# Layer 0 mixture: per-token expert weights formed by one Vector instruction per tile and summed by the Scalar engine

A Trainium2 kernel in raw Bass, reviewed for correctness before it was run.

## The reference

~~~python
import numpy as np
import jax
import jax.numpy as jnp
def _softmax(x, axis=-1):
    return jax.nn.softmax(x, axis=axis)
def _gelu(x):
    return jax.nn.gelu(x, approximate=True)
def _silu(x):
    return jax.nn.silu(x)
def _sigmoid(x):
    return jax.nn.sigmoid(x)
def _layernorm(x, axis=-1, eps=1e-05):
    m = jnp.mean(x, axis=axis, keepdims=True)
    v = jnp.var(x, axis=axis, keepdims=True)
    return (x - m) / jnp.sqrt(v + eps)
def _scatter_add(tgt, idx, src, axis=0):
    return tgt.at[idx].add(src)
def _segment_sum(src, seg, n):
    return jax.ops.segment_sum(src, seg, n)
kernel_name = 'mk_seq_preln_d2_jaxref_r8_3889a9'
def setup_inputs(seed: int=0):
    np.random.seed(seed)
    _w = jnp.asarray
    def _L0_attn_setup():
        import jax, jax.numpy as jnp
        import numpy as np
        import math
        D_MODEL = 256
        NUM_HEAD = 16
        HEAD_DIM = D_MODEL // NUM_HEAD
        def _trunc_normal(key, shape, std):
            return jax.random.truncated_normal(key, -3.0, 3.0, shape, dtype=jnp.float32) * std
        key = jax.random.key(seed)
        kx, kp, ko = jax.random.split(key, 3)
        b, s = (4, 256)
        x = jax.random.normal(kx, (b, s, D_MODEL), dtype=jnp.float32)
        sigma_p = math.sqrt(2.0 / (D_MODEL + 3 * D_MODEL))
        w_project = _trunc_normal(kp, (3 * D_MODEL, D_MODEL), sigma_p)
        sigma_o = math.sqrt(2.0 / (D_MODEL + D_MODEL))
        w_out = _trunc_normal(ko, (D_MODEL, D_MODEL), sigma_o)
        return {'x': x, 'w_project': w_project, 'w_out': w_out}
    _L0_attn_in = _L0_attn_setup()
    def _L0_ffn_setup():
        import jax, jax.numpy as jnp
        import numpy as np
        TOP_K = 2
        key = jax.random.key(seed)
        k1, k2, k3, k4, k5 = jax.random.split(key, 5)
        B, S, H, O, E = (2, 128, 256, 256, 8)
        hidden_states = jax.random.normal(k1, (B, S, H), dtype=jnp.float32)
        router_w = jax.random.normal(k2, (O * E, H), dtype=jnp.float32) * 0.02
        router_b = jnp.zeros((O * E,), dtype=jnp.float32)
        expert_w = jax.random.normal(k3, (E, O, H), dtype=jnp.float32) * 0.02
        expert_b = jnp.zeros((E, O), dtype=jnp.float32)
        return {'hidden_states': hidden_states, 'router_w': router_w, 'router_b': router_b, 'expert_w': expert_w, 'expert_b': expert_b}
    _L0_ffn_in = _L0_ffn_setup()
    def _L1_attn_setup():
        import jax, jax.numpy as jnp
        import numpy as np
        NUM_HEADS = 16
        NUM_KV_HEADS = 4
        HEAD_DIM = 128
        HIDDEN = 256
        SEQ = 256
        BATCH = 2
        Q_PER_GROUP = NUM_HEADS // NUM_KV_HEADS
        GROUP_SIZE = (Q_PER_GROUP + 2) * HEAD_DIM
        TOTAL_PROJ = NUM_KV_HEADS * GROUP_SIZE
        key = jax.random.key(seed)
        k1, k2, k3 = jax.random.split(key, 3)
        x = jax.random.normal(k1, (SEQ, BATCH, HIDDEN), dtype=jnp.float32)
        w_qkv = jax.random.normal(k2, (TOTAL_PROJ, HIDDEN), dtype=jnp.float32) * 0.02
        w_proj = jax.random.normal(k3, (HIDDEN, NUM_HEADS * HEAD_DIM), dtype=jnp.float32) * 0.02
        return {'x': x, 'w_qkv': w_qkv, 'w_proj': w_proj}
    _L1_attn_in = _L1_attn_setup()
    def _L1_ffn_setup():
        import jax, jax.numpy as jnp
        import numpy as np
        BLOCK_SIZE = 32
        HIDDEN_SIZE = 256
        MLP_DIM = 2048
        NVFP4_LUT = jnp.array([0.0, 0.5, 1.0, 1.5, 2.0, 3.0, 4.0, 6.0, 0.0, -0.5, -1.0, -1.5, -2.0, -3.0, -4.0, -6.0], dtype=jnp.float32)
        def dequant_nvfp4(W_packed, scales, block=BLOCK_SIZE):
            N = W_packed.shape[0]
            low = W_packed & 15
            high = W_packed >> 4 & 15
            idx = jnp.stack([low, high], axis=-1).reshape(N, -1)
            vals = NVFP4_LUT[idx]
            K = vals.shape[1]
            vals = vals.reshape(N, K // block, block) * scales[:, :, None]
            return vals.reshape(N, K)
        key = jax.random.key(seed)
        ks = jax.random.split(key, 7)
        x = jax.random.normal(ks[0], (4, 32, HIDDEN_SIZE), dtype=jnp.float32)
        gate_W_packed = jax.random.randint(ks[1], (MLP_DIM, HIDDEN_SIZE // 2), 0, 32, dtype=jnp.int32)
        gate_scales = jax.random.uniform(ks[2], (MLP_DIM, HIDDEN_SIZE // BLOCK_SIZE), dtype=jnp.float32) * 0.1 + 0.001
        up_W_packed = jax.random.randint(ks[3], (MLP_DIM, HIDDEN_SIZE // 2), 0, 32, dtype=jnp.int32)
        up_scales = jax.random.uniform(ks[4], (MLP_DIM, HIDDEN_SIZE // BLOCK_SIZE), dtype=jnp.float32) * 0.1 + 0.001
        down_W_packed = jax.random.randint(ks[5], (HIDDEN_SIZE, MLP_DIM // 2), 0, 32, dtype=jnp.int32)
        down_scales = jax.random.uniform(ks[6], (HIDDEN_SIZE, MLP_DIM // BLOCK_SIZE), dtype=jnp.float32) * 0.1 + 0.001
        return {'x': x, 'gate_W_packed': gate_W_packed, 'gate_scales': gate_scales, 'up_W_packed': up_W_packed, 'up_scales': up_scales, 'down_W_packed': down_W_packed, 'down_scales': down_scales}
    _L1_ffn_in = _L1_ffn_setup()
    _d = {'L0_attn_x': _L0_attn_in['x'], 'L0_attn_w_project': _L0_attn_in['w_project'], 'L0_attn_w_out': _L0_attn_in['w_out'], 'L0_ffn_router_w': _L0_ffn_in['router_w'], 'L0_ffn_router_b': _L0_ffn_in['router_b'], 'L0_ffn_expert_w': _L0_ffn_in['expert_w'], 'L0_ffn_expert_b': _L0_ffn_in['expert_b'], 'L1_attn_w_qkv': _L1_attn_in['w_qkv'], 'L1_attn_w_proj': _L1_attn_in['w_proj'], 'L1_ffn_gate_W_packed': _L1_ffn_in['gate_W_packed'], 'L1_ffn_gate_scales': _L1_ffn_in['gate_scales'], 'L1_ffn_up_W_packed': _L1_ffn_in['up_W_packed'], 'L1_ffn_up_scales': _L1_ffn_in['up_scales'], 'L1_ffn_down_W_packed': _L1_ffn_in['down_W_packed'], 'L1_ffn_down_scales': _L1_ffn_in['down_scales']}
    _x0 = _d['L0_attn_x']
    _d['L0_attn_x'] = jax.random.normal(jax.random.fold_in(jax.random.key(seed), 1), (4, 512, 256), dtype=_x0.dtype)
    del _x0
    return _d
def reference(L0_attn_x, L0_attn_w_project, L0_attn_w_out, L0_ffn_router_w, L0_ffn_router_b, L0_ffn_expert_w, L0_ffn_expert_b, L1_attn_w_qkv, L1_attn_w_proj, L1_ffn_gate_W_packed, L1_ffn_gate_scales, L1_ffn_up_W_packed, L1_ffn_up_scales, L1_ffn_down_W_packed, L1_ffn_down_scales):
    def _L0_attn_ref(x, w_project, w_out):
        import jax, jax.numpy as jnp
        import numpy as np
        import math
        D_MODEL = 256
        NUM_HEAD = 16
        HEAD_DIM = D_MODEL // NUM_HEAD
        def _trunc_normal(key, shape, std):
            return jax.random.truncated_normal(key, -3.0, 3.0, shape, dtype=jnp.float32) * std
        b, s, d = x.shape
        qkv = jnp.einsum('bsd,od->bso', x, w_project)
        qkv = qkv.reshape(b, s, 3, NUM_HEAD, HEAD_DIM)
        qkv = jnp.transpose(qkv, (2, 0, 3, 1, 4))
        q, k, v = (qkv[0], qkv[1], qkv[2])
        att = jnp.einsum('bhqd,bhkd->bhqk', q, k) / math.sqrt(HEAD_DIM)
        causal = jnp.triu(jnp.ones((s, s), dtype=bool), k=1)
        att = jnp.where(causal[None, None, :, :], jnp.float32(-1000000000.0), att)
        att = jax.nn.softmax(att, axis=-1)
        out = jnp.einsum('bhqk,bhkd->bhqd', att, v)
        out = jnp.transpose(out, (0, 2, 1, 3)).reshape(b, s, d)
        return jnp.einsum('bsd,od->bso', out, w_out)
    def _L0_ffn_ref(hidden_states, router_w, router_b, expert_w, expert_b):
        import jax, jax.numpy as jnp
        import numpy as np
        TOP_K = 2
        B, S, H = hidden_states.shape
        E, O, _ = expert_w.shape
        T = B * S
        h = hidden_states.reshape(T, H)
        logits = (h @ router_w.T + router_b).reshape(T, O, E)
        probs = jax.nn.softmax(logits.astype(jnp.float32), axis=-1)
        w, sel = jax.lax.top_k(probs, TOP_K)
        w = w / jnp.sum(w, axis=-1, keepdims=True)
        w = w.astype(h.dtype)
        t_idx = jnp.arange(T)[:, None, None]
        c = jnp.zeros((T, E), dtype=h.dtype).at[t_idx, sel].add(w)
        expert_out = jnp.einsum('th,eoh->teo', h, expert_w) + expert_b[None, :, :]
        final = jnp.einsum('te,teo->to', c, expert_out)
        return final.reshape(B, S, O)
    def _L1_attn_ref(x, w_qkv, w_proj):
        import jax, jax.numpy as jnp
        import numpy as np
        NUM_HEADS = 16
        NUM_KV_HEADS = 4
        HEAD_DIM = 128
        HIDDEN = 256
        SEQ = 256
        BATCH = 2
        Q_PER_GROUP = NUM_HEADS // NUM_KV_HEADS
        GROUP_SIZE = (Q_PER_GROUP + 2) * HEAD_DIM
        TOTAL_PROJ = NUM_KV_HEADS * GROUP_SIZE
        s, b, _ = x.shape
        qkv = jnp.einsum('sbh,ph->sbp', x, w_qkv)
        qkv = qkv.reshape(s, b, NUM_KV_HEADS, GROUP_SIZE)
        q = qkv[..., :Q_PER_GROUP * HEAD_DIM].reshape(s, b, NUM_HEADS, HEAD_DIM)
        k = qkv[..., Q_PER_GROUP * HEAD_DIM:(Q_PER_GROUP + 1) * HEAD_DIM]
        v = qkv[..., (Q_PER_GROUP + 1) * HEAD_DIM:]
        q = q.transpose(1, 2, 0, 3)
        k = jnp.repeat(k.transpose(1, 2, 0, 3), Q_PER_GROUP, axis=1)
        v = jnp.repeat(v.transpose(1, 2, 0, 3), Q_PER_GROUP, axis=1)
        scale = 1.0 / jnp.sqrt(jnp.asarray(HEAD_DIM, dtype=x.dtype))
        scores = jnp.einsum('bhsd,bhtd->bhst', q, k) * scale
        attn = jax.nn.softmax(scores, axis=-1)
        out = jnp.einsum('bhst,bhtd->bhsd', attn, v)
        out = out.transpose(2, 0, 1, 3).reshape(s, b, NUM_HEADS * HEAD_DIM)
        return jnp.einsum('sbe,he->sbh', out, w_proj)
    def _L1_ffn_ref(x, gate_W_packed, gate_scales, up_W_packed, up_scales, down_W_packed, down_scales):
        import jax, jax.numpy as jnp
        import numpy as np
        BLOCK_SIZE = 32
        HIDDEN_SIZE = 256
        MLP_DIM = 2048
        NVFP4_LUT = jnp.array([0.0, 0.5, 1.0, 1.5, 2.0, 3.0, 4.0, 6.0, 0.0, -0.5, -1.0, -1.5, -2.0, -3.0, -4.0, -6.0], dtype=jnp.float32)
        def dequant_nvfp4(W_packed, scales, block=BLOCK_SIZE):
            N = W_packed.shape[0]
            low = W_packed & 15
            high = W_packed >> 4 & 15
            idx = jnp.stack([low, high], axis=-1).reshape(N, -1)
            vals = NVFP4_LUT[idx]
            K = vals.shape[1]
            vals = vals.reshape(N, K // block, block) * scales[:, :, None]
            return vals.reshape(N, K)
        B, S, H = x.shape
        xt = x.reshape(B * S, H)
        Wg = dequant_nvfp4(gate_W_packed, gate_scales)
        Wu = dequant_nvfp4(up_W_packed, up_scales)
        Wd = dequant_nvfp4(down_W_packed, down_scales)
        gate = jnp.einsum('th,nh->tn', xt, Wg)
        up = jnp.einsum('th,nh->tn', xt, Wu)
        gelu = jnp.tanh(0.7978845608028654 * (gate + 0.044715 * gate ** 3)) * gate * 0.5 + gate * 0.5
        inter = gelu * up
        out = jnp.einsum('tn,hn->th', inter, Wd)
        return out.reshape(B, S, H)
    x = L0_attn_x
    x = x + _L0_attn_ref(_layernorm(x, axis=-1), L0_attn_w_project, L0_attn_w_out)
    x = x + _L0_ffn_ref(_layernorm(x, axis=-1), L0_ffn_router_w, L0_ffn_router_b, L0_ffn_expert_w, L0_ffn_expert_b)
    x = x + _L1_attn_ref(_layernorm(x, axis=-1), L1_attn_w_qkv, L1_attn_w_proj)
    x = x + _L1_ffn_ref(_layernorm(x, axis=-1), L1_ffn_gate_W_packed, L1_ffn_gate_scales, L1_ffn_up_W_packed, L1_ffn_up_scales, L1_ffn_down_W_packed, L1_ffn_down_scales)
    return x
_drawn_inputs = setup_inputs
def setup_inputs(seed=0):
    import zlib
    import numpy as np
    out = dict(_drawn_inputs(seed))
    spreads = {'L0_ffn_router_b': (0.0, 0.1), 'L0_ffn_expert_b': (0.0, 0.1)}
    factors = {'L1_attn_w_qkv': 8.0, 'L1_attn_w_proj': 8.0}
    for name, (base, spread) in spreads.items():
        noise = np.random.default_rng([zlib.crc32(name.encode()), seed]).standard_normal(out[name].shape)
        drawn = base * np.exp(spread * noise) if base else spread * noise
        out[name] = jnp.asarray(drawn.astype(out[name].dtype))
    for name, factor in factors.items():
        out[name] = (out[name] * factor).astype(out[name].dtype)
    return out
~~~

## The kernel before

This version passed the check below.

Parts that the change does not touch are left out, as marked.

~~~python
from contextlib import ExitStack
from itertools import chain, islice
import numpy as np
import concourse.bass as bass
from concourse import mybir
F32 = mybir.dt.float32
F32R = mybir.dt.float32r
BF16 = mybir.dt.bfloat16
I32 = mybir.dt.int32
ALU = mybir.AluOpType
ACT = mybir.ActivationFunctionType
AX_X = mybir.AxisListType.X
P = 128
B = 4
S = 512
D = 256
KC = D // P
G = S // P
BANK = 512
EPS = 1e-5
class Store:
    def __init__(self, nc, stack):
        self.nc, self.stack = nc, stack
    def sb(self, name, shape, dt, side="left"):
        return self.stack.enter_context(self.nc.sbuf_tensor(name, shape, dt, side=side))
    def sem(self, name):
        return self.stack.enter_context(self.nc.semaphore(name))
# ... lines 28 to 46 left out
E = 8
EO = E * D
H1 = 16
KV = 4
HQ = H1 // KV
HD1 = 128
GROUP = (HQ + 2) * HD1
NW = KV * GROUP
FF = 2048
UC = 256
NC = FF // UC
DQ = 11
class Dequant:
# ... lines 60 to 76 left out
    def pieces(self, dve, n, parity, use, w_lo, w_hi):
# ... lines 78 to 87 left out
        return [made(k, ins) for k, ins in enumerate([
# ... lines 89 to 94 left out
            lambda: dve.scalar_tensor_tensor(mag, code, 6.0, mag, ALU.max, ALU.add),
            lambda: dve.scalar_tensor_tensor(mag, mag, -16.0, s, ALU.add, ALU.mult),
            lambda: dve.tensor_tensor(i32, i32, self.sign, ALU.bitwise_xor),
            lambda: dve.tensor_scalar(w_hi, mag, 0.5, None, ALU.mult),
            lambda: dve.scalar_tensor_tensor(w_lo, mag, 0.5, w_hi, ALU.mult, ALU.subtract),
        ])]
H0 = 16
HD0 = D // H0
HG = 4
NG = H0 // HG
HB = 32
STK = 4 * HD0
SHIFT = 96
NEG = -3.0e38
# ... lines 109 to 119 left out
PREPARE = [("xT", 0), ("xT", 1), ("qk", 0), ("qk", 1), ("qk", 2), ("qk", 3)]
START = PREPARE + max_work(0) + max_work(1)[:2] + [("turn", 0)] + max_work(1)[2:]
# ... lines 122 to 146 left out
def layer0_attention(nc, glob, A):
    X, ps, ident, identb = glob["X"], glob["ps"], glob["ident"], glob["identb"]
    passed_dve, passed_pool, passed_sp = glob["passed"]
    scratch_q, scratch_k = glob["scratch_q"], glob["scratch_k"]
    with ExitStack() as stack:
# ... lines 152 to 178 left out
        EQ = EO // B
# ... lines 180 to 186 left out
        NEXT = 9
        STACKED = 16 * 8
# ... lines 189 to 200 left out
        MAXB, STB, PVB, SELB = (0, 1), (2, 4), 6, 7
        BATCH_WORK = sum(map(len, bank_work(False, False)))
        def bank(n, width=BANK, off=0):
            return ps[:, n * BANK + off:n * BANK + off + width]
        ST_UNITS = [(0, (0, 1)), (0, (2, 3)), (1, (0, 1)), (1, (2, 3)), (2, (0, 1, 2, 3)), (3, (0, 1, 2, 3))]
# ... lines 206 to 215 left out
        LAST_WORK = len(START) - 2 + BATCH_WORK * (B - 1) + sum(map(len, bank_work(False, True)))
# ... lines 217 to 222 left out
        with nc.Block() as block:
# ... lines 224 to 291 left out
            def _(pool):
# ... lines 293 to 298 left out
                pool.wait_ge(const, 3)
                pool.affine_select(out=maskneg[:, :], in_=maskneg[:, :], compare_op=ALU.is_ge, fill=NEG, base=0,
                                   pattern=[[-1, P]], channel_multiplier=1).then_inc(const, 1)
                pool.affine_select(out=sel[:, :].rearrange("p (h r) -> p h r", r=HB),
# ... lines 303 to 305 left out
                def split_next(b):
                    def after(n, ins):
                        def piece():
                            if n is not None:
                                wait_alone(pool, s_next, NEXT * b + n, passed_pool)
                            ins().then_inc(s_next, 1)
                        return piece
                    r_hi, r_lo, e_hi, e_lo = (q[:, b] for q in quarters)
                    def first():
                        wait_alone(pool, load_next, 32 * b + 32, passed_pool)
                        pool.tensor_copy(r_hi, w_next[:, 0, :, :]).then_inc(s_next, 1)
                    def first_bias():
                        wait_alone(pool, load_b, 32 * b + 32, passed_pool)
                        if not (isinstance(b, int) and b == 0):
                            wait_alone(pool, s_b3, 96 * b, passed_pool)
                        pool.tensor_copy(b_part[:, 0, :], b_next[:, :]).then_inc(s_next, 1)
                    return [
                        first,
                        after(None, lambda: pool.tensor_copy(e_hi, w_next[:, 1, :, :])),
                        first_bias,
                        after(1, lambda: pool.tensor_tensor(r_lo, w_next[:, 0, :, :], r_hi.bitcast(F32), ALU.subtract)),
                        after(2, lambda: pool.tensor_tensor(e_lo, w_next[:, 1, :, :], e_hi, ALU.subtract)),
                        after(3, lambda: pool.tensor_tensor(b_next[:, :], b_next[:, :], b_part[:, 0, :], ALU.subtract)),
                        after(6, lambda: pool.tensor_copy(b_part[:, 1, :], b_next[:, :])),
                        after(7, lambda: pool.tensor_tensor(b_next[:, :], b_next[:, :], b_part[:, 1, :], ALU.subtract)),
                        after(8, lambda: pool.tensor_copy(b_part[:, 2, :], b_next[:, :])),
                    ]
                def root(b):
                    wait_alone(pool, s_mv, G * b + G, passed_pool)
                    pool.tensor_scalar(rstd[:, :], mv[:, :, 1], EPS, None, ALU.add).then_inc(s_rstd, 1)
                    wait_alone(pool, s_rstd, 2 * b + 1, passed_pool)
                    pool.tensor_tensor(rstd[:, :], rstd[:, :], half[:, :], ALU.pow).then_inc(s_rstd, 1)
                root(0)
# ... lines 339 to 344 left out
                def batch(b, first, last):
# ... lines 346 to 348 left out
                    for g in range(NG):
                        for u, (kt, heads) in enumerate(ST_UNITS):
                            wait_alone(pool, s_exp, 6 * (NG * b + g) + u + 1, passed_pool)
                            t = pt[kt][:, heads[0]:heads[-1] + 1, 0:P]
                            pool.affine_select(out=t, in_=t, compare_op=ALU.is_ge, fill=0.0, base=0,
                                               pattern=[[0, len(heads)], [1, P]],
                                               channel_multiplier=-1).then_inc(s_msk, 1)
# ... lines 356 to 478 left out
            def _(act):
                act.wait_ge(load, 16)
                act.activation(w_hi[:, :, :], w_f[:, :, :], ACT.Copy).then_inc(wsplit_hi, 1)
                act.wait_ge(const_v, 3)
                def take(b, n, parity, kind, arg):
                    if kind == "xT":
                        act.wait_ge(s_work, n + 1)
                        act.activation(xT_hi[:, arg, :], bank(MAXB[parity]), ACT.Copy).then_inc(s_xhi, 1)
                    if kind == "qk":
                        act.wait_ge(s_work, n + 1)
                        reach(act, s_scr, 64 * b)
                        act.activation(qk_hi[:, arg, :], bank(MAXB[parity]), ACT.Copy,
                                       scale=(HD0 ** -0.5 if arg < 2 else 1.0)).then_inc(s_qkhi, 1)
                for n, (kind, arg) in enumerate(START):
# ... lines 493 to 502 left out
                def batch(b, first, last):
                    for g, order, n, odd in schedule(b, first, last):
# ... lines 505 to 513 left out
                        reach(act, s_oT, t)
                        act.activation(o_raw[:, :], bank(PVB), ACT.Copy).then_inc(s_raw, 1)
                all_batches(act, batch)
            @block.vector
            def _(dve):
# ... lines 519 to 533 left out
                def normalised(b):
                    dve.wait_ge(s_rstd, 2 * b + 2)
                    for g in range(G):
                        dve.tensor_scalar(xn[:, g, :], X[:, b, g, :], mv[:, g, 0:1], rstd[:, g:g + 1],
                                          ALU.subtract, ALU.mult).then_inc(s_xn, 1)
                def take(b, n, parity, kind, arg, ahead, t_next=0):
                    src = bank(MAXB[parity])
# ... lines 541 to 543 left out
                    elif kind == "qk":
                        dve.wait_ge(s_qkhi, 4 * ahead + arg + 1)
                        reach(dve, s_scr, 64 * ahead)
                        ins = dve.scalar_tensor_tensor(qk_lo[:, arg, :], src, (HD0 ** -0.5 if arg < 2 else 1.0),
                                                       qk_hi[:, arg, :], ALU.mult, ALU.subtract)
                    elif kind == "v":
                        dve.wait_ge(s_work, n + 1)
                        ins = dve.tensor_copy(v[:, 2 * arg:2 * arg + 2, :, 0:HD0],
                                              src.rearrange("p (t h d) -> p t h d", t=2, d=HD0))
                    elif kind == "turn":
                        dve.wait_ge(s_work, n + 1)
                        reach(dve, s_shift, 32 * t_next)
                        dve.tensor_scalar(mt_hi[:, :], src[0:HG * G, 0:P], -1.0, None, ALU.mult).then_inc(s_mthi, 1)
                        dve.wait_ge(s_mthi, t_next + 1)
                        ins = dve.scalar_tensor_tensor(mt_lo[:, :], src[0:HG * G, 0:P], -1.0, mt_hi[:, :], ALU.mult,
                                                       ALU.subtract)
                    elif kind == "proj":
# ... lines 561 to 584 left out
                def normalise(t, g, q):
                    dve.wait_ge(s_den, t + 1)
                    dve.reciprocal(rec[:, P * q:P * (q + 1)], bank(SELB, P, P * q)).then_inc(s_rec, 1)
                    if q == G - 1:
                        dve.wait_ge(s_rec, G * (t + 1))
                        dve.tensor_tensor(oT[:, g, :], o_raw[:, :], rec[:, :], ALU.mult).then_inc(s_oT, 1)
                normalised(0)
                for n, (kind, arg) in enumerate(START):
# ... lines 593 to 611 left out
NU = EO // BANK
STEP = 1.5 * 2.0 ** -22
ZERO_STEP = 2.0 ** -100
# ... lines 615 to 621 left out
def layer0_mixture(nc, glob, A):
    X, ps, ident = glob["X"], glob["ps"], glob["ident"]
    passed_dve, passed_pool, _ = glob["passed"]
    with ExitStack() as stack:
        st = Store(nc, stack)
        rw_hi, rw_lo, ew_hi, ew_lo = (glob[n] for n in ("rw_hi", "rw_lo", "ew_hi", "ew_lo"))
        b3 = glob["stage"][0:4, :, :]
        q_next = st.sb("q_next", [P, KC, NW // B], F32)
        p_next = st.sb("p_next", [P, H1 // B, D], F32)
        wq_q = [w[:, :, :].rearrange("p c (q n) -> p q c n", q=B) for w in (glob["wq_hi"], glob["wq_lo"])]
        wp_q = [w[:, :, :].rearrange("p (q h) n -> p q h n", q=B) for w in (glob["wp_hi"], glob["wp_lo"])]
        ones4 = st.sb("ones4", [4, P], BF16)
        ties = st.sb("ties", [P, E, P], BF16)
        mag = st.sb("mag_logits", [P, E, D], BF16)
        stats = st.sb("stats1", [P, 4, 6], F32)
        mv = st.sb("mv1", [P, 4, 2], F32)
        rstd = st.sb("rstd1", [P, 4], F32)
        half = st.sb("half1", [P, 4], F32)
        xn = st.sb("xn1", [P, 4, D], F32)
        xr_hi = st.sb("xr_hi", [P, KC, S], F32R)
        xr_lo = st.sb("xr_lo", [P, KC, S], F32R)
        xf = st.sb("xf", [P, KC, S], F32)
        xb_hi = [st.sb(f"xb_hi{n}", [P, KC, P], BF16) for n in range(2)]
        xb_lo = [st.sb(f"xb_lo{n}", [P, KC, P], BF16) for n in range(2)]
        lg = [st.sb(f"lg{n}", [P, E, D], F32) for n in range(2)]
        far, wt = st.sb("far", [P, E, D], F32), st.sb("wt", [P, E, D], F32)
        s4, h4 = st.sb("s4", [P, 4, D], F32), st.sb("h4", [P, 4, D], F32)
        h2, a2, c2 = (st.sb(n, [P, 2, D], F32) for n in ("h2", "a2", "c2"))
        m1, n1, c1, m2, both, mid = (st.sb(n, [P, D], F32) for n in ("m1", "n1", "c1", "m2", "both", "mid"))
        cw = [st.sb(f"cw{n}", [P, E], F32) for n in range(2)]
        load_next, s_next, const = st.sem("load_next1"), st.sem("next1"), st.sem("const1")
        NEXT = 2
        s_next_hi = st.sem("next1_hi")
        s_stat, s_mv, s_rstd = st.sem("stat1"), st.sem("mv1s"), st.sem("rstd1s")
        s_xn, s_tp, s_xhi, s_xlo = st.sem("xn1s"), st.sem("tp1"), st.sem("xhi1"), st.sem("xlo1")
        s_xbhi, s_xblo = st.sem("xb1hi"), st.sem("xb1lo")
        s_rt, s_lg, s_top = st.sem("router"), st.sem("logits"), st.sem("topk")
        s_mid, s_far, s_wt, s_cw = st.sem("from_middle"), st.sem("from_second"), st.sem("sigmoids"), st.sem("token_weights")
        s_c, s_u = st.sem("summed"), st.sem("experts")
        s_abs, s_pert = st.sem("magnitudes"), st.sem("ties_broken")
        TOP = 12
        def bank(n, width=BANK, off=0):
            return ps[:, n * BANK + off:n * BANK + off + width]
        def over_experts(a, experts=E):
            return a[:, :].rearrange("p (o n) -> p o n", o=1).to_broadcast([P, experts, D])
        def all_batches(eng, batch):
            batch(0, True, False)
            with eng.Fori(1, B - 1) as b:
                batch(b, False, False)
            batch(B - 1, False, True)
        def tiles(b, last):
            for t in range(4):
                yield t, 4 * b + t, ((b, t + 1) if t < 3 else None if last else (b + 1, 0))
        with nc.Block() as block:
            @block.sync
            def _(sp):
                def batch(b, first, last):
                    reach(sp, s_next, NEXT * b)
                    sp.dma_start(q_next[:, :, :], A["w_qkv"].rearrange("(c p) (q n) -> q p c n", p=P, q=B)[b]
                                 ).then_inc(load_next, 16)
                    sp.dma_start(p_next[:, :, :], A["w_proj"].rearrange("(q h p) n -> q p h n", p=P, q=B)[b]
                                 ).then_inc(load_next, 16)
                all_batches(sp, batch)
            @block.gpsimd
            def _(pool):
                pool.memset(half[:, :], -0.5).then_inc(const, 1)
                pool.memset(ones4[:, :], 1.0).then_inc(const, 1)
                for e in range(E):
                    pool.tensor_scalar(ties[:, e, :], glob["identb"][:, :], tie_break(e), None, ALU.mult).then_inc(const, 1)
                def split_next(b, k):
                    wait_alone(pool, s_next_hi, 2 * b + k + 1, passed_pool)
                    w, (hi, lo) = ((q_next, wq_q), (p_next, wp_q))[k]
                    pool.tensor_tensor(lo[:, b], w[:, :, :], hi[:, b], ALU.subtract).then_inc(s_next, 1)
                def tile_low(n, t):
                    wait_alone(pool, s_xbhi, n + 1, passed_pool)
                    pool.tensor_tensor(xb_lo[t % 2][:, :, :], xf[:, :, P * t:P * (t + 1)], xb_hi[t % 2][:, :, :],
                                       ALU.subtract).then_inc(s_xblo, 1)
                def from_middle(n, t):
                    wait_alone(pool, s_top, TOP * n + TOP, passed_pool)
                    if not isinstance(n, int) or n:
                        wait_alone(pool, s_cw, E * n, passed_pool)
                    pool.tensor_tensor(wt[:, :, :], lg[t % 2][:, :, :], over_experts(mid), ALU.subtract).then_inc(s_mid, 1)
                rstd_ops(pool, mv, rstd, half, s_mv, s_rstd, 0, passed_pool)
                tile_low(0, 0)
                from_middle(0, 0)
                def batch(b, first, last):
                    for t, n, after in tiles(b, last):
                        if t == 1 and not last:
                            rstd_ops(pool, mv, rstd, half, s_mv, s_rstd, b + 1, passed_pool)
                        if after:
                            tile_low(n + 1, after[1])
                            from_middle(n + 1, after[1])
                        if t % 2:
                            split_next(b, t // 2)
                all_batches(pool, batch)
            @block.tensor
            def _(pe):
                pe.wait_ge(const, 2 + E)
                def products(out, x_hi, x_lo, w_hi, w_lo, cols, bias):
                    pe.matmul(out, ones4[:, :], bias, start=True, stop=False)
                    for c in range(KC):
                        pe.matmul(out, x_hi(c), w_hi[:, c, cols], start=False, stop=False)
                        pe.matmul(out, x_hi(c), w_lo[:, c, cols], start=False, stop=False)
                        mm = pe.matmul(out, x_lo(c), w_hi[:, c, cols], start=False, stop=(c == KC - 1))
                    return mm
                def x_transposed(b):
                    pe.wait_ge(s_xn, 4 * b + 4)
                    reach(pe, s_lg, NU * 4 * b)
                    for c in range(KC):
                        for t in range(4):
                            tr = pe.transpose(bank(c, P, P * t), xn[:, t, P * c:P * (c + 1)], ident[:, :])
                        tr.then_inc(s_tp, 1)
                def router(b, n, t):
                    if t == 0:
                        pe.wait_ge(s_xhi, 4 * b + 4)
                        pe.wait_ge(s_xlo, 2 * b + 2)
# ... lines 738 to 743 left out
                    for u in range(NU):
# ... lines 745 to 748 left out
                        mm.then_inc(s_pert, 1)
                def experts(n, t):
                    pe.wait_ge(s_xbhi, n + 1)
                    pe.wait_ge(s_xblo, n + 1)
                    for u in range(NU):
                        reach(pe, s_c, E * (n - 1) + 2 * (u + 1))
                        cols = slice(BANK * u, BANK * (u + 1))
                        products(bank(4 + u), lambda c: xb_hi[t % 2][:, c, :], lambda c: xb_lo[t % 2][:, c, :],
                                 ew_hi, ew_lo, cols, b3[:, 1, cols]).then_inc(s_u, 1)
                x_transposed(0)
                router(0, 0, 0)
                def batch(b, first, last):
                    for t, n, after in tiles(b, last):
                        if after:
                            router(after[0], n + 1, after[1])
                        if t == 2 and not last:
                            x_transposed(b + 1)
                        experts(n, t)
                all_batches(pe, batch)
            @block.scalar
            def _(act):
                def x_parts(b):
                    reach(act, s_xblo, 4 * b)
                    for c in range(KC):
                        act.wait_ge(s_tp, 2 * b + c + 1)
                        act.activation(xr_hi[:, c, :], bank(c), ACT.Copy).then_inc(s_xhi, 1)
                        act.activation(xf[:, c, :], bank(c), ACT.Copy).then_inc(s_xhi, 1)
                def tile_high(b, n, t):
                    act.wait_ge(s_xhi, 4 * b + 4)
                    reach(act, s_u, NU * (n - 1))
                    act.activation(xb_hi[t % 2][:, :, :], xf[:, :, P * t:P * (t + 1)], ACT.Copy).then_inc(s_xbhi, 1)
                def logits(n, t):
                    for u in range(NU):
                        act.wait_ge(s_rt, NU * n + u + 1)
                        act.activation(mag[:, 2 * u:2 * u + 2, :], bank(u).rearrange("p (e o) -> p e o", e=2),
                                       ACT.Abs).then_inc(s_abs, 1)
                    for u in range(NU):
                        act.wait_ge(s_pert, NU * n + u + 1)
                        if u == 0:
                            reach(act, s_mid, n - 1)
                            reach(act, s_far, n - 1)
                        act.activation(lg[t % 2][:, 2 * u:2 * u + 2, :],
                                       bank(u).rearrange("p (e o) -> p e o", e=2), ACT.Copy).then_inc(s_lg, 1)
                def sigmoids(n):
                    act.wait_ge(s_mid, n + 1)
                    act.activation(wt[:, :, :], wt[:, :, :], ACT.Sigmoid, scale=2.0).then_inc(s_wt, 1)
                x_parts(0)
                tile_high(0, 0, 0)
                logits(0, 0)
                sigmoids(0)
                def batch(b, first, last):
                    for t, n, after in tiles(b, last):
                        if after:
                            tile_high(after[0], n + 1, after[1])
                            logits(n + 1, after[1])
                        if t == 2 and not last:
                            x_parts(b + 1)
                        if after:
                            sigmoids(n + 1)
                        if t == 0:
                            act.wait_ge(load_next, 32 * b + 32)
                            act.activation(wq_q[0][:, b], q_next[:, :, :], ACT.Copy).then_inc(s_next_hi, 1)
                            act.activation(wp_q[0][:, b], p_next[:, :, :], ACT.Copy).then_inc(s_next_hi, 1)
                all_batches(act, batch)
            @block.vector
            def _(dve):
                dve.wait_ge(const, 2)
                def statistics(b):
                    for j in range(4):
                        dve.bn_stats(stats[:, j, :], X[:, b, j, :]).then_inc(s_stat, 1)
                    for j in range(4):
                        wait_alone(dve, s_stat, 4 * b + j + 1, passed_dve)
                        dve.bn_aggr(mv[:, j, :], stats[:, j, :]).then_inc(s_mv, 1)
                def normalised(b):
                    dve.wait_ge(s_rstd, 2 * b + 2)
                    for j in range(4):
                        dve.tensor_scalar(xn[:, j, :], X[:, b, j, :], mv[:, j, 0:1], rstd[:, j:j + 1],
                                          ALU.subtract, ALU.mult).then_inc(s_xn, 1)
                def x_low(b):
                    for c in range(KC):
                        dve.wait_ge(s_xhi, 4 * b + 2 * c + 2)
                        dve.tensor_tensor(xr_lo[:, c, :], xf[:, c, :], xr_hi[:, c, :].bitcast(F32), ALU.subtract).then_inc(s_xlo, 1)
                class Steps:
                    def __init__(self, sem, start):
                        self.sem, self.start, self.done = sem, start, 0
                    def free(self, ins):
                        self.done += 1
                        ins.then_inc(self.sem, 1)
                    def step(self, ins):
                        self.free(ins)
                        dve.wait_ge(self.sem, self.start + self.done)
                def two_greatest(n, t):
                    L = lg[t % 2]
                    do = Steps(s_top, TOP * n)
                    dve.wait_ge(s_lg, NU * n + NU)
                    do.free(dve.tensor_tensor(h4[:, :, :], L[:, 0:4, :], L[:, 4:8, :], ALU.max))
                    do.step(dve.tensor_tensor(s4[:, :, :], L[:, 0:4, :], L[:, 4:8, :], ALU.min))
                    do.free(dve.tensor_tensor(h2[:, :, :], h4[:, 0:2, :], h4[:, 2:4, :], ALU.max))
                    do.free(dve.tensor_tensor(c2[:, :, :], s4[:, 0:2, :], s4[:, 2:4, :], ALU.max))
                    do.step(dve.tensor_tensor(a2[:, :, :], h4[:, 0:2, :], h4[:, 2:4, :], ALU.min))
                    do.free(dve.tensor_tensor(a2[:, :, :], a2[:, :, :], c2[:, :, :], ALU.max))
                    do.free(dve.tensor_tensor(m1[:, :], h2[:, 0, :], h2[:, 1, :], ALU.max))
                    do.step(dve.tensor_tensor(n1[:, :], h2[:, 0, :], h2[:, 1, :], ALU.min))
                    do.step(dve.tensor_tensor(c1[:, :], a2[:, 0, :], a2[:, 1, :], ALU.max))
                    do.step(dve.tensor_tensor(m2[:, :], n1[:, :], c1[:, :], ALU.max))
                    do.step(dve.tensor_tensor(both[:, :], m1[:, :], m2[:, :], ALU.add))
                    if not isinstance(n, int) or n:
                        dve.wait_ge(s_mid, n)
                    do.free(dve.tensor_scalar(mid[:, :], both[:, :], 0.5, None, ALU.mult))
                    assert do.done == TOP
                def from_second(n, t):
                    dve.tensor_tensor(far[:, :, :], lg[t % 2][:, :, :], over_experts(m2), ALU.subtract).then_inc(s_far, 1)
                def token_weights(n, t):
                    dve.wait_ge(s_far, n + 1)
                    dve.wait_ge(s_wt, n + 1)
                    for e in range(E):
                        dve.scalar_tensor_tensor(wt[:, e, :], far[:, e, :], 0.0, wt[:, e, :], ALU.is_ge, ALU.mult,
                                                 accum_out=cw[t % 2][:, e:e + 1]).then_inc(s_cw, 1)
                def weigh(b, n, t):
                    c_t = cw[t % 2]
                    dve.wait_ge(s_cw, E * n + E)
                    x = X[:, b, t, :]
                    for u in range(NU):
                        dve.wait_ge(s_u, NU * n + u + 1)
                        for e in (0, 1):
                            dve.scalar_tensor_tensor(x, bank(4 + u, D, D * e), c_t[:, 2 * u + e:2 * u + e + 1], x,
                                                     ALU.mult, ALU.add).then_inc(s_c, 1)
                            dve.wait_ge(s_c, E * n + 2 * u + e + 1)
                statistics(0)
                normalised(0)
                x_low(0)
                two_greatest(0, 0)
                from_second(0, 0)
                token_weights(0, 0)
                def batch(b, first, last):
                    for t, n, after in tiles(b, last):
                        if t == 1 and not last:
                            statistics(b + 1)
                        if t == 2 and not last:
                            normalised(b + 1)
                        if after:
                            two_greatest(n + 1, after[1])
                        if t == 2 and not last:
                            x_low(b + 1)
                        weigh(b, n, t)
                        if after:
                            from_second(n + 1, after[1])
                            token_weights(n + 1, after[1])
                all_batches(dve, batch)
T8 = 32
OC = 4
NB = S // P
SCALE1 = HD1 ** -0.5
def layer1_attention(nc, glob, A):
    X, ps, ident = glob["X"], glob["ps"], glob["ident"]
    passed_dve, passed_pool, passed_sp = glob["passed"]
    with ExitStack() as stack:
        st = Store(nc, stack)
# ... lines 907 to 926 left out
        UNITS = [(name, k) for k in range(NC // G) for name in ("gate", "up")]
# ... lines 928 to 944 left out
        NM = KV * (HQ + 1)
        SMA, SMB = 4, 7
        TURNED, MASKED, MAXED, SHIFTED = 1, 2, 3, SMA
# ... lines 948 to 956 left out
        QK = NM // NB
        with nc.Block() as block:
# ... lines 959 to 968 left out
            def _(pool):
                pool.memset(half[:, :], -0.5).then_inc(const, 1)
                pool.memset(mask[:, :], -1.0e30).then_inc(const, 1)
                for m in range(P // 8):
                    pool.wait_ge(const, 2 + m)
                    mk = mask[:, :].rearrange("p (b q) -> p b q", q=8)
                    pool.affine_select(out=mk, in_=mk, compare_op=ALU.not_equal, fill=0.0, base=-8 * m,
                                       pattern=[[0, 4], [-1, 8]], channel_multiplier=1).then_inc(const, 1)
                rstd_ops(pool, mv, rstd, half, s_mv, s_rstd, 0, passed_pool)
                with pool.Fori(1, G) as g:
                    rstd_ops(pool, mv, rstd, half, s_mv, s_rstd, g, passed_pool)
            @block.tensor
            def _(pe):
# ... lines 982 to 1065 left out
            def _(act):
                def x_high(g):
                    for c in range(KC):
                        act.wait_ge(s_tp, 2 * g + c + 1)
                        act.activation(xT_hi[:, c, :].rearrange("p (o b q) -> p b o q", b=B, q=8),
                                       bank(4 + c).rearrange("p (b o q) -> p b o q", b=B, q=8),
                                       ACT.Copy).then_inc(s_xhi, 1)
                def queries_keys_high(g, tiles):
                    for m in tiles:
                        act.wait_ge(s_qk, NM * g + m + 1)
                        act.activation(qk_hi[:, m // (HQ + 1), m % (HQ + 1), :], bank(m % 2),
                                       ACT.Copy).then_inc(s_qkhi, 1)
                def value_rows(g):
                    for j in range(NB):
                        act.wait_ge(s_v, NB * g + j + 1)
                        act.activation(v[:, j, :, :], bank(4 + j).rearrange("p (k n) -> p k n", k=KV),
                                       ACT.Copy).then_inc(s_vev, 1)
                def exponentials(g, j):
                    n = NB * g + j
                    act.wait_ge(s_sma, SMA * n + SHIFTED)
                    act.activation(sc[j % 2][:, :, :], sc[j % 2][:, :, :], ACT.Exp, scale=SCALE1).then_inc(s_ex, 1)
                def outputs_hi(g, j, kv_heads):
                    n = NB * g + j
                    for k in kv_heads:
                        act.wait_ge(s_pv, KV * n + k + 1)
                        act.activation(o_tile(oT_hi, j, k), bank(4 + k).rearrange("p (n q) -> p n q", q=T8),
                                       ACT.Copy).then_inc(s_ohi, 1)
                x_high(0)
                queries_keys_high(0, range(NM))
# ... lines 1095 to 1108 left out
            def _(dve):
# ... lines 1110 to 1128 left out
                def softmax_b(g, j):
# ... lines 1130 to 1137 left out
                    dve.tensor_tensor(s[:, :, :], s[:, :, :],
                                      z[:, :].rearrange("p (h o) -> p h o", o=1).to_broadcast([P, H1, T8]),
                                      ALU.mult).then_inc(s_smb, 1)
                    yield
                    dve.wait_ge(s_smb, SMB * n + 3)
# ... lines 1143 to 1168 left out
                def normalised(g):
                    dve.wait_ge(s_rstd, 2 * g + 2)
                    for b in range(B):
                        dve.tensor_scalar(xn[:, b, :], X[:, b, g, :], mv[:, b, 0:1], rstd[:, b:b + 1],
                                          ALU.subtract, ALU.mult).then_inc(s_xn, 1)
                def x_low(g):
                    for c in range(KC):
# ... lines 1176 to 1213 left out
MT = FF // P
GELU_C = 0.7978845608028654
GELU_A = 0.044715
def layer1_mlp(nc, glob, A):
    X, ps, ident = glob["X"], glob["ps"], glob["ident"]
    passed_dve, passed_pool, passed_sp = glob["passed"]
    with ExitStack() as stack:
        st = Store(nc, stack)
# ... lines 1222 to 1244 left out
        PAIR = [m % 3 for m in range(MT - 2)] + [0, 2]
        XPAIR = PAIR[MT - 3]
# ... lines 1247 to 1251 left out
        with nc.Block() as block:
# ... lines 1253 to 1257 left out
            def _(pool):
                pool.memset(half[:, :], -0.5).then_inc(const, 1)
                rstd_ops(pool, mv, rstd, half, s_mv, s_rstd, 0, passed_pool)
                with pool.Fori(1, B) as b:
                    rstd_ops(pool, mv, rstd, half, s_mv, s_rstd, b, passed_pool)
            @block.tensor
            def _(pe):
# ... lines 1265 to 1317 left out
            def _(act):
                def x_high(b):
                    for c in range(2):
                        act.wait_ge(s_tp, 2 * b + c + 1)
                        act.activation(xT_hi[:, c, :], bank(2 * XPAIR + c), ACT.Copy).then_inc(s_xhi, 1)
                def square(n, m):
                    act.wait_ge(s_gu, 2 * n + 2)
# ... lines 1325 to 1330 left out
                def high(n, m):
                    act.wait_ge(s_it, n + 1)
                    reach(act, s_dn, n - 1)
                    act.activation(it_hi[m % 2][:, :], it[m % 2][:, :], ACT.Copy).then_inc(s_ihi, 1)
                x_high(0)
                def batch(b, first, last):
# ... lines 1337 to 1347 left out
            def _(dve):
# ... lines 1349 to 1354 left out
                def normalised(b):
                    dve.wait_ge(s_rstd, 2 * b + 2)
                    for t in range(4):
                        dve.tensor_scalar(xn[:, t, :], X[:, b, t, :], mv[:, t, 0:1], rstd[:, t:t + 1],
                                          ALU.subtract, ALU.mult).then_inc(s_xn, 1)
                def x_low(b):
                    for c in range(2):
                        dve.wait_ge(s_xhi, 2 * b + c + 1)
                        dve.tensor_tensor(xT_lo[:, c, :], bank(2 * XPAIR + c), xT_hi[:, c, :], ALU.subtract).then_inc(s_xlo, 1)
                def inner(n, m):
                    dve.wait_ge(s_sq, n + 1)
                    dve.scalar_tensor_tensor(g2[m % 2][:, :], g2[m % 2][:, :], 1.0, bank(2 * PAIR[m]),
                                             ALU.add, ALU.mult).then_inc(s_in, 1)
                def inter(n, m):
                    dve.wait_ge(s_th, n + 1)
                    dve.scalar_tensor_tensor(th[m % 2][:, :], th[m % 2][:, :], 1.0, bank(2 * PAIR[m]),
                                             ALU.add, ALU.mult).then_inc(s_gate, 1)
                    dve.wait_ge(s_gate, n + 1)
                    dve.scalar_tensor_tensor(it[m % 2][:, :], th[m % 2][:, :], 0.5, bank(2 * PAIR[m] + 1),
                                             ALU.mult, ALU.mult).then_inc(s_it, 1)
                def low(n, m):
                    dve.wait_ge(s_ihi, n + 1)
# ... lines 1377 to 1411 left out
def build(nc, A, out, phases=(1, 2, 3, 4)):
    with ExitStack() as stack:
        st = Store(nc, stack)
        X = st.sb("X", [P, B, G, D], F32)
        ident = st.sb("ident", [P, P], F32)
        identb = st.sb("identb", [P, P], BF16)
        ps = stack.enter_context(nc.psum_tensor("ps", [P, 8 * BANK], F32))
# ... lines 1419 to 1421 left out
        glob = {
# ... lines 1423 to 1427 left out
            "scratch_q": nc.dram_tensor("scratch_q", [2, D, S], BF16, kind="Internal").ap(),
            "scratch_k": nc.dram_tensor("scratch_k", [2, D, S], BF16, kind="Internal").ap(),
# ... lines 1430 to 1460 left out
def layouts(L0_attn_x, L0_attn_w_project, L0_attn_w_out, L0_ffn_router_w, L0_ffn_router_b, L0_ffn_expert_w,
            L0_ffn_expert_b, L1_attn_w_qkv, L1_attn_w_proj, L1_ffn_gate_W_packed, L1_ffn_gate_scales,
            L1_ffn_up_W_packed, L1_ffn_up_scales, L1_ffn_down_W_packed, L1_ffn_down_scales):
    E, O = L0_ffn_expert_b.shape
# ... lines 1465 to 1484 left out
def kernel(**inputs):
# ... lines 1486 to 1489 left out
    A = {name: nc.dram_tensor(f"in_{name}", a.shape, mybir.dt.from_np(a.dtype), kind="ExternalInput").ap()
         for name, a in arrays.items()}
    out = nc.dram_tensor("out", arrays["x"].shape, F32, kind="ExternalOutput").ap()
# ... lines 1493 to 1496 left out
~~~

## The change

The change takes work off the Vector engine in the mixture's top-two weighting. One `scalar_tensor_tensor` over all eight experts now masks the sigmoids into `far`. Eight ScalarE `ACT.Copy` activations with `accum_out` then sum each expert's 256 columns into `cw`. A new semaphore, `s_kept`, announces the masked tile to ScalarE and releases `wt` to the Pool engine, and `s_cw` now counts ScalarE's sums.

~~~diff
--- before.py
+++ after.py
@@ -656,9 +656,9 @@
         s_xn, s_tp, s_xhi, s_xlo = st.sem("xn1s"), st.sem("tp1"), st.sem("xhi1"), st.sem("xlo1")
         s_xbhi, s_xblo = st.sem("xb1hi"), st.sem("xb1lo")
         s_rt, s_lg, s_top = st.sem("router"), st.sem("logits"), st.sem("topk")
         s_mid, s_far, s_wt, s_cw = st.sem("from_middle"), st.sem("from_second"), st.sem("sigmoids"), st.sem("token_weights")
-        s_c, s_u = st.sem("summed"), st.sem("experts")
+        s_kept, s_c, s_u = st.sem("kept"), st.sem("summed"), st.sem("experts")
         s_abs, s_pert = st.sem("magnitudes"), st.sem("ties_broken")
         TOP = 12
         def bank(n, width=BANK, off=0):
             return ps[:, n * BANK + off:n * BANK + off + width]
@@ -698,9 +698,9 @@
                                        ALU.subtract).then_inc(s_xblo, 1)
                 def from_middle(n, t):
                     wait_alone(pool, s_top, TOP * n + TOP, passed_pool)
                     if not isinstance(n, int) or n:
-                        wait_alone(pool, s_cw, E * n, passed_pool)
+                        wait_alone(pool, s_kept, n, passed_pool)
                     pool.tensor_tensor(wt[:, :, :], lg[t % 2][:, :, :], over_experts(mid), ALU.subtract).then_inc(s_mid, 1)
                 rstd_ops(pool, mv, rstd, half, s_mv, s_rstd, 0, passed_pool)
                 tile_low(0, 0)
                 from_middle(0, 0)
@@ -791,12 +791,18 @@
                                        bank(u).rearrange("p (e o) -> p e o", e=2), ACT.Copy).then_inc(s_lg, 1)
                 def sigmoids(n):
                     act.wait_ge(s_mid, n + 1)
                     act.activation(wt[:, :, :], wt[:, :, :], ACT.Sigmoid, scale=2.0).then_inc(s_wt, 1)
+                def token_weights(n, t):
+                    act.wait_ge(s_kept, n + 1)
+                    for e in range(E):
+                        act.activation(far[:, e, :], far[:, e, :], ACT.Copy, accum_out=cw[t % 2][:, e:e + 1]
+                                       ).then_inc(s_cw, 1)
                 x_parts(0)
                 tile_high(0, 0, 0)
                 logits(0, 0)
                 sigmoids(0)
+                token_weights(0, 0)
                 def batch(b, first, last):
                     for t, n, after in tiles(b, last):
                         if after:
                             tile_high(after[0], n + 1, after[1])
@@ -804,8 +810,9 @@
                         if t == 2 and not last:
                             x_parts(b + 1)
                         if after:
                             sigmoids(n + 1)
+                            token_weights(n + 1, after[1])
                         if t == 0:
                             act.wait_ge(load_next, 32 * b + 32)
                             act.activation(wq_q[0][:, b], q_next[:, :, :], ACT.Copy).then_inc(s_next_hi, 1)
                             act.activation(wp_q[0][:, b], p_next[:, :, :], ACT.Copy).then_inc(s_next_hi, 1)
@@ -856,15 +863,15 @@
                         dve.wait_ge(s_mid, n)
                     do.free(dve.tensor_scalar(mid[:, :], both[:, :], 0.5, None, ALU.mult))
                     assert do.done == TOP
                 def from_second(n, t):
+                    reach(dve, s_cw, E * n)
                     dve.tensor_tensor(far[:, :, :], lg[t % 2][:, :, :], over_experts(m2), ALU.subtract).then_inc(s_far, 1)
                 def token_weights(n, t):
                     dve.wait_ge(s_far, n + 1)
                     dve.wait_ge(s_wt, n + 1)
-                    for e in range(E):
-                        dve.scalar_tensor_tensor(wt[:, e, :], far[:, e, :], 0.0, wt[:, e, :], ALU.is_ge, ALU.mult,
-                                                 accum_out=cw[t % 2][:, e:e + 1]).then_inc(s_cw, 1)
+                    dve.scalar_tensor_tensor(far[:, :, :], far[:, :, :], 0.0, wt[:, :, :], ALU.is_ge, ALU.mult
+                                             ).then_inc(s_kept, 1)
                 def weigh(b, n, t):
                     c_t = cw[t % 2]
                     dve.wait_ge(s_cw, E * n + E)
                     x = X[:, b, t, :]
~~~

## The check

The check is the build for the chip, then a run in the instruction-level simulator with its race detector on. The run must end, and the outputs must be finite and agree with the reference within bounds. The ways it can end:

A. it passes
B. a data race: two accesses to the same memory (SBUF, PSUM or DRAM) that nothing orders, a PSUM bank conflict among them
C. a semaphore race: a wait that different increments can meet, or an increment or clear that is not ordered with a wait and can change what the wait sees
D. deadlock or hang: instructions wait on each other for ever, whether the build finds the cycle, the simulator stops, or the run times out
E. NaN or inf turns up in an output or on the way
F. wrong values: finite, but they differ from the reference by more than the check allows
G. a read of memory that was never written or still holds another tile's data, or an access out of bounds
H. the build refuses the kernel: no space, an operand or instruction that the hardware rules do not allow, or a check of the builder such as low-precision accumulation
I. the chip stops the program with an error

## The review, before the run

Tiles are n = 0..15 (B = 4, four per batch) and E = 8. `s_kept` rises by 1 per tile, from DVE only. `s_cw` rises by 8 per tile, from ScalarE only. Final values are 16 and 128. `weigh(15)` waits for 8·15+8 = 128, so counts and waits agree. The peeled first batch, the `Fori` batches and the peeled last batch all use the same formulas in n.

**`far`** (riskiest, since it is a single buffer now touched by two engines).
- DVE writes it in `from_second(n)`, and `dve.wait_ge(s_far, n + 1)` orders the in-place mask after that.
- ScalarE starts after `act.wait_ge(s_kept, n + 1)` and rewrites each slice in place.
- The next `from_second(n+1)` runs `reach(dve, s_cw, E * n)` with its own n, so it waits for 8(n+1), meaning all eight copies of tile n. `weigh(n)` before it has already waited for that value.
- At n = 0 the target is 0. `reach` evidently skips non-positive targets, because PE already passes `E * (n - 1) + 2 * (u + 1)` at n = 0.

**`wt`.** Pool writes it, ScalarE applies the sigmoid in place, and DVE only reads it now.
- Pool's refill for tile n waits for `s_kept` ≥ n, so the mask of tile n-1 has completed.
- ScalarE no longer needs `wt` after the mask, so the earlier release is sound.
- Sigmoid(n-1) comes before that refill through `s_wt`, then DVE, then `s_kept`.

**`cw`.** ScalarE writes `cw[t % 2]` and DVE reads it after `dve.wait_ge(s_cw, E * n + E)`.
- The slot is rewritten at n+2, after `s_kept` ≥ n+3.
- That mask follows `weigh(n)` and `weigh(n+1)` in DVE order, and `weigh` waits on `s_c` after every instruction. No read is still in flight.

**`lg`, `mid`, `m2`.** Their guards (`s_mid`, `s_far`) are unchanged. `from_second(n)` is complete before the next `two_greatest` because the mask waits on `s_far`.

**Deadlock.** ScalarE now stalls in `token_weights(n+1)` until DVE has done `two_greatest(n+1)`, `weigh(n)`, `from_second(n+1)` and the mask.
- `two_greatest(n+1)` needs `logits(n+1)`, which ScalarE issued earlier.
- At t = 2, `x_low(b+1)` needs `x_parts(b+1)`, placed before `sigmoids(n+1)`.
- `weigh(n)` needs `s_cw` from the previous ScalarE trip and `experts(n)`. PE reaches that after `router(n+1)` and, at t = 2, `x_transposed(b+1)`. Those need logits copies ScalarE has already issued, and `xn` from `normalised(b+1)`, earlier on DVE.
- The mask needs `s_wt`, which ScalarE posts just before stalling. Pool's `from_middle(n+1)` needs `s_top` from `two_greatest(n+1)` and `s_kept` ≥ n+1.
- Pool's `split_next(b, 0)` at t = 1 waits for weight copies ScalarE makes at the end of t = 0. ScalarE's stall there depends on Pool's t = 0 work, not on that split.
- The prologue has the same order: sigmoid(0), mask(0), sums(0). The last tile has no `after`, and its sums were issued one trip earlier. No cycle found.

**Semaphore ordering.** Each counter has one incrementing engine that works in order, so no wait can be met by a different producer. The dynamic waits have the form of existing ones.

**Operands.** `far` and `wt` are contiguous F32 `[P, E, D]` starting at partition 0, so the two-input DVE instruction has no quadrant mismatch. In-place output uses identical addresses. No PSUM is touched, and one extra semaphore is the only allocation.

**Numerics.** The mask expression is unchanged. The sum is 256 fp32 values in either version. The Trainium skill's "ScalarE activation tables" page says the accumulator adds fp32 results along the free dimension.

**Least trust.** The place is `ACT.Copy` with `accum_out`, a form that no shown ScalarE line uses. It must start each sum afresh and signal only after `cw` is written. If it added onto `cw` instead, the first use would read unwritten bytes. The ordinary meaning of the operand is one fresh sum per instruction, as the replaced DVE form gave.

Chances: A 88%, B 3%, C 1%, D 2%, E 1%, F 2%, G 1%, H 2%, I 0%.

Forecast: A

## The result

The version passed the check. It also gave the right result on a Trainium2 chip.

## An earlier try

An earlier version of this change failed with a data race:

~~~text
RaceCondition: Single-core race (core 0)
WRITE(summed_away) without proper synchronization with prior op WRITE(summed_away) which is Activation instruction #152, but this WRITE is only synchronized with Activation instructions through #151.
Prior Instruction I-5140 : ACT Activation wait:S[kept]>=1 out=[dt.bfloat16@summed_away_set:[[256, 128], [1, 256]], dt.float32@cw0_set:[[8, 128], [1, 1]]] in=[dt.float32@far_set:[[2048, 128], [1, 256]], 0, 1, 0] func=ActivationFunctionType.Copy  update:S[token_weights]++1
Current Instruction I-5141 : ACT Activation out=[dt.bfloat16@summed_away_set:[[256, 128], [1, 256]], dt.float32@cw0_set+1:[[8, 128], [1, 1]]] in=[dt.float32@far_set+256:[[2048, 128], [1, 256]], 0, 1, 0] func=ActivationFunctionType.Copy  update:S[token_weights]++1
~~~

From that version to this one:

~~~diff
--- before.py
+++ after.py
@@ -643,19 +643,18 @@
         xf = st.sb("xf", [P, KC, S], F32)
         xb_hi = [st.sb(f"xb_hi{n}", [P, KC, P], BF16) for n in range(2)]
         xb_lo = [st.sb(f"xb_lo{n}", [P, KC, P], BF16) for n in range(2)]
         lg = [st.sb(f"lg{n}", [P, E, D], F32) for n in range(2)]
         far, wt = st.sb("far", [P, E, D], F32), st.sb("wt", [P, E, D], F32)
         s4, h4 = st.sb("s4", [P, 4, D], F32), st.sb("h4", [P, 4, D], F32)
         h2, a2, c2 = (st.sb(n, [P, 2, D], F32) for n in ("h2", "a2", "c2"))
         m1, n1, c1, m2, both, mid = (st.sb(n, [P, D], F32) for n in ("m1", "n1", "c1", "m2", "both", "mid"))
         cw = [st.sb(f"cw{n}", [P, E], F32) for n in range(2)]
-        summed = st.sb("summed_away", [P, D], BF16)
         load_next, s_next, const = st.sem("load_next1"), st.sem("next1"), st.sem("const1")
         NEXT = 2
         s_next_hi = st.sem("next1_hi")
         s_stat, s_mv, s_rstd = st.sem("stat1"), st.sem("mv1s"), st.sem("rstd1s")
         s_xn, s_tp, s_xhi, s_xlo = st.sem("xn1s"), st.sem("tp1"), st.sem("xhi1"), st.sem("xlo1")
         s_xbhi, s_xblo = st.sem("xb1hi"), st.sem("xb1lo")
         s_rt, s_lg, s_top = st.sem("router"), st.sem("logits"), st.sem("topk")
         s_mid, s_far, s_wt, s_cw = st.sem("from_middle"), st.sem("from_second"), st.sem("sigmoids"), st.sem("token_weights")
         s_kept, s_c, s_u = st.sem("kept"), st.sem("summed"), st.sem("experts")
@@ -790,19 +789,19 @@
                             reach(act, s_far, n - 1)
                         act.activation(lg[t % 2][:, 2 * u:2 * u + 2, :],
                                        bank(u).rearrange("p (e o) -> p e o", e=2), ACT.Copy).then_inc(s_lg, 1)
                 def sigmoids(n):
                     act.wait_ge(s_mid, n + 1)
                     act.activation(wt[:, :, :], wt[:, :, :], ACT.Sigmoid, scale=2.0).then_inc(s_wt, 1)
                 def token_weights(n, t):
                     act.wait_ge(s_kept, n + 1)
                     for e in range(E):
-                        act.activation(summed[:, :], far[:, e, :], ACT.Copy, accum_out=cw[t % 2][:, e:e + 1]
+                        act.activation(far[:, e, :], far[:, e, :], ACT.Copy, accum_out=cw[t % 2][:, e:e + 1]
                                        ).then_inc(s_cw, 1)
                 x_parts(0)
                 tile_high(0, 0, 0)
                 logits(0, 0)
                 sigmoids(0)
                 token_weights(0, 0)
                 def batch(b, first, last):
                     for t, n, after in tiles(b, last):
                         if after:
~~~

## Which parts matter

Each of these was run through the same check:

- the change without its part at lines 860 to 866 (from `dve.tensor_tensor(far[:, :, :], lg[t % 2][:, :, :], over_experts(m2), `) of the kernel before: deadlocked ("DeadlockException: Deadlock detected! / simulate(): machine quiescent with 45 timeline(s) still parked — deadlock: /   core 0 I-13304: parked on SemWait { wait: SyncWait { sync_type: semaphore, id: 143, ant_name: Some("next1"), wait_mode: sem_ge_reg, wait_value: None, wait_reg: Some("SP_tmp_3797") }, receive_overhead_ns: 0 }")

## Why

**Eight sums, back to back on ScalarE.** This is the place an earlier try decides. That version sent the copies to one scratch tile, `summed_away`, and failed: "WRITE(summed_away) without proper synchronization with prior op WRITE(summed_away)". Both instructions were ScalarE's and adjacent, with no wait between them. The detector counted the second as synchronized only through #151, while the earlier writer was #152. Place in the same queue was not taken as order between two writes of the same bytes.

The new line is `act.activation(far[:, e, :], far[:, e, :], ACT.Copy, accum_out=cw[t % 2][:, e:e + 1]`. Each of the eight instructions overwrites only its own 256-column slice, and that slice is its own input. The `cw` outputs are eight different columns. No two of the eight share bytes, so no wait between them is needed. A wait on `s_cw` after each sum into a shared scratch tile should also order them; that was not run.

**`far` across tiles.** For tile n, DVE writes `far`, waits for `s_far` ≥ n+1, masks in place and raises `s_kept`. ScalarE starts its copies after `act.wait_ge(s_kept, n + 1)`. The next `from_second(n+1)` asks for `s_cw` ≥ 8(n+1), so all eight copies of tile n are complete. `weigh(n)`, just before it on DVE, already waits for `E * n + E`, the same number. The added `reach` therefore repeats an order that exists. Removing only that line was not run.

**`wt`.** Its last reader for tile n-1 is the DVE mask. Pool's refill for tile n waits for `s_kept` ≥ n, which says that mask is done.

**`cw`.** Two buffers alternate. ScalarE rewrites tile n's buffer at tile n+2, after `s_kept` ≥ n+3. On DVE that mask follows `weigh(n)`, whose every instruction is waited for through `s_c`.

**Progress.** On ScalarE, `token_weights(n+1)` stands after `logits(n+1)`, after `x_parts(b+1)` when t = 2, and after `sigmoids(n+1)`. DVE's mask needs all of these. With the sums before the sigmoid, ScalarE would wait for `s_kept` while DVE's mask waited for `s_wt` from a later ScalarE instruction. That slip was not run.

**The part left out.** Without the DVE hunk, DVE raises `s_cw` itself and nothing raises `s_kept`.
- ScalarE parks in its prologue at `token_weights(0, 0)`, waiting for `s_kept` ≥ 1.
- `tile_high` for tile 1 lies behind that, so `s_xbhi` stays at 1.
- Pool's first trip of batch 0 begins with `tile_low` for tile 1, which needs `s_xbhi` ≥ 2. Its `split_next` calls come later.
- SP's batch 1 needs `s_next` ≥ 2 from those calls. This fits the printed parked wait on "next1".

The run shows that the producer of `s_kept` is needed. It does not test the `reach` by itself, since both were left out together.

**Numbers.** The masked product is the same expression. If `accum_out` added onto old bytes, the first use would read unwritten `cw`. The pass shows the sums are good enough for the bounds; how far their rounding differs from the DVE form is not shown.

## On a chip

A simulator pass alone would leave open whether the silicon's `ACT.Copy` with an accumulator output starts each sum afresh and lands it before its semaphore rises. The reported Trainium2 run gave the right result, so the sums that DVE read in that run were good; it does not by itself prove the order of the landing and the semaphore. Nothing shown covers other timings, beyond the code's explicit wait on `s_cw` before DVE reads `cw`.

## The review in hindsight

The forecast was right. The steps that decided it were the counts for `far`, `wt` and `cw` with real numbers, and the walk through ScalarE's new stall against what DVE needs for `two_greatest`, `x_low`, `weigh` and the mask. The review also saw that `weigh(n)` already waits for the value the new `reach` asks for.

One real gap remains. On the ordinary output of the eight sums it says only that ScalarE "rewrites each slice in place". It never asks whether two adjacent ScalarE writes, with no wait between them, touch the same bytes. That is exactly where the earlier try failed. The answer was in the line itself: `far[:, e, :]` and `cw[t % 2][:, e:e + 1]` both move with `e`. The review put its least trust in the meaning of `accum_out` instead. That was a fair doubt, but it was not the place where this design had already broken.

## What to carry to other kernels

When an instruction is run only for its accumulator, its ordinary output is still a write and needs an owner. Repeated unsynchronised writes to one scratch tile were reported as a race even on a single engine. Check that each such instruction has bytes of its own, for example its own input slice when no later reader needs it, or a wait before the same bytes are written again, and check that their reuse in the next iteration is ordered too.

When work moves between engines, check that every new semaphore has its producer, and that the new consumer's wait stands after everything the producer still needs from that engine.
